# A change to a kernel

A Trainium2 kernel in raw Bass. Each change is traced through the code before it is run; then its result is given, and at the end why.

## The inputs

From the reference program:

~~~python
kernel_name = 'mk_audio_tower_d1_tok_audfeat1024_r4_892d62'
~~~

The reference program's inputs, by name, type and shape:

~~~text
x: float32 [128, 256, 8]
L0_tok_conv_w: float32 [8, 64, 16]
L0_tok_emb_w: float32 [256, 512]
L0_tok_emb_b: float32 [256]
L0_attn_Wq: float32 [256, 256]
L0_attn_bq: float32 [256]
L0_attn_Wl: float32 [256, 64]
L0_attn_bl: float32 [64]
L0_attn_Wk: float32 [64, 256]
L0_attn_bk: float32 [256]
L0_attn_Wv: float32 [64, 256]
L0_attn_bv: float32 [256]
L0_attn_Wo: float32 [256, 256]
L0_attn_bo: float32 [256]
L0_ffn_router_weight: float32 [16, 256]
L0_ffn_e_bias: float32 [16]
L0_ffn_gate_w: float32 [16, 128, 256]
L0_ffn_up_w: float32 [16, 128, 256]
L0_ffn_down_w: float32 [16, 256, 128]
L0_ffn_sh_gate_w: float32 [256, 256]
L0_ffn_sh_up_w: float32 [256, 256]
L0_ffn_sh_down_w: float32 [256, 256]
~~~

## The kernel

This version passes the check below. Parts that the changes do not touch are left out, as marked.

~~~python
from contextlib import ExitStack
import concourse.bass as bass
from concourse import mybir
F32 = mybir.dt.float32
F32R = mybir.dt.float32r
ALU = mybir.AluOpType
ACT = mybir.ActivationFunctionType
AX_X = mybir.AxisListType.X
P = 128
TOK = 2048
SEQ = 16
D = 256
KD = D // P
CH = 512
NCH = TOK // CH
NT = CH // P
Q = 32
NQ = P // Q
NB = 2 * NQ * NT * 2
NE = 16
NSH = 2
NU = NE + NSH
NGRP, TOPG, TOPK = 4, 2, 4
EPG = NE // NGRP
SCALE = 16 ** -0.5
ROUTE_SCALE = 2.5
EPS = 1e-5
C_BQ, C_BL, C_BK, C_BV, C_EVEN, C_ODD, NCOL = 0, 2, 3, 5, 7, 8, 9
W_Q, W_L, W_K, W_V, W_O, W_R, W_END = 0, 512, 768, 1024, 1280, 1792, 1824
STEPS = 17
ROUTE_OPS = 25
def tower(nc, x_t, tok_w, attn_w, ffn_w, cols, rows, tri, ident, out_t):
    at = {"end": (nc.sbuf_base + 63) // 64 * 64}
    def sb(name, shape, dt=F32, over=None):
        size = 4
        for n in shape[1:]:
# ... lines 37 to 43 left out
    with ExitStack() as ctx:
        def sem(name):
            return ctx.enter_context(nc.semaphore(name))
        def pair(name):
            return sem(name + "0"), sem(name + "1")
        def psum(name, shape):
            return ctx.enter_context(nc.psum_tensor(name, shape, F32))
# ... lines 51 to 62 left out
        row = sb("row", [P, 2 * D + NE])
        tri_s = sb("tri_s", [P, NE * NE + NGRP * NGRP])
# ... lines 65 to 73 left out
        of = sb("of", [P, KD, CH], over="xn")
# ... lines 75 to 84 left out
        comb_hl = sb("comb_hl", [P, NT, 2 * NE], F32R)
# ... lines 86 to 90 left out
        rt = sb("rt", [P, 4, NT * NE])
        rg = sb("rg", [P, 10, NT * NGRP])
# ... lines 93 to 110 left out
        fw_h_done, fw_l_done = sem("fw_h_done"), sem("fw_l_done")
# ... lines 112 to 123 left out
        lg_mm, lg_sb, lg_tr, lg_tok, lg_exp = (sem(x) for x in ("lg_mm", "lg_sb", "lg_tr", "lg_tok", "lg_exp"))
# ... lines 125 to 129 left out
        w_mm, down = sem("w_mm"), sem("down")
        po_free = sem("po_free")
        out_sb, stored = sem("out_sb"), sem("stored")
        block = ctx.enter_context(nc.Block())
        def par(c):
            return c % 2
        def bc(ap, n):
            return ap.unsqueeze(len(ap.shape)).to_broadcast([*ap.shape, n])
        def value(eng, n):
            return n if isinstance(n, int) else eng.snap(n)
        def grouped(ap):
            return ap.rearrange("p (b t n) -> p b t n", b=NQ, t=NT)
        def by_group(ap):
            return ap.rearrange("p (t b n) -> p b t n", b=NQ, t=NT)
        @block.sync
        def _(sp):
# ... lines 146 to 150 left out
            def load_x(c, first=False):
                if not first:
                    sp.wait_ge(h0_mm, c)
                sp.dma_start(x_s[:, :], x_t[:, bass.ds(c * CH, CH)]).then_inc(x_in, 16)
            def store(c):
                sp.wait_ge(out_sb, c + 1)
                sp.dma_start(out_t[:, :, bass.ds(c * CH, CH)], out_s[:, :, :]).then_inc(stored, 16)
# ... lines 158 to 160 left out
            sp.dma_start(row[:, :], rows).then_inc(small_in, 16)
            sp.dma_start(ident_s[:, :], ident).then_inc(small_in, 16)
            sp.dma_start(tri_s[:, :], tri).then_inc(small_in, 16)
            sp.dma_start(aw_s[:, :], attn_w).then_inc(aw_in, 16)
            for u in range(NU):
                load_expert(u)
            with sp.Fori(0, NCH - 1) as c:
                load_x(c + 1)
                store(c)
            store(NCH - 1)
            sp.wait_ge(stored, 16 * NCH)
        @block.tensor
        def _(pe):
# ... lines 174 to 181 left out
            def transpose_xn(i):
                for k in range(KD):
                    for t in range(NT):
                        last = pe.transpose(pre[:, k, t * P:(t + 1) * P], xn[:, t, k * P:(k + 1) * P], ident_s[:, :])
                last.then_inc(xn_tr[i], 1)
            def prefix(s, c, first=False):
# ... lines 188 to 192 left out
                    for t in range(NT):
                        last = pe.matmul(pre_tok[:, t, :], x_s[:, t * P:(t + 1) * P], w_tok[:, :], start=True, stop=True)
                    last.then_inc(h0_mm, 1)
                if s == 1:
                    pe.wait_ge(ln_xn[0], c + 1)
                    transpose_xn(0)
                if s == 2:
                    pe.wait_ge(xn_hi[0], c + 1)
                    pe.wait_ge(xn_lo[0], c + 1)
                    x = [lambda k, i=i: xnt[:, i, k, :] for i in range(2)]
# ... lines 203 to 205 left out
                    last.then_inc(q_mm, 1)
                    w = [lambda k, a=a: a[:, W_L + k * P:W_L + k * P + P] for a in (aw_h, aw_l)]
                    split_mm(pre[:, 2, :], w, x, range(KD), range(KD), True, True).then_inc(lat_mm, 1)
                if s == 3:
                    pe.wait_ge(lat_l, c + 1)
                    k_half(c, 0)
                    pe.wait_ge(q_done, c + 1)
                    for t in range(NT):
                        for i, w in enumerate((aw_h, aw_l)):
                            last = pe.matmul(pre_tok[:, t, :], s1[:, t * P:(t + 1) * P], w[:, W_V:W_V + D], start=i == 0, stop=i == 1)
                    last.then_inc(v_mm, 1)
                if s == 4:
                    pe.wait_ge(k_even[0], c + 1)
                    pe.wait_ge(k_odd[0], c + 1)
                    k_half(c, 1)
                if s in (5, 6):
                    m = s - 5
                    n = value(pe, c + 1)
                    pe.wait_ge(tok_in, 16)
                    pe.wait_ge(k_even[m], n)
# ... lines 226 to 238 left out
                        if g % 2 == 0:
                            last.then_inc(sc_row[m][g // 2], 1)
                    last.then_inc(sc_mm[m], 1)
                if s in (8, 9):
                    m = s - 8
                    n = value(pe, c + 1)
                    pe.wait_ge(tok_in, 16)
                    pe.wait_ge(pt_done if m == 0 else o_done[0], n)
# ... lines 247 to 257 left out
                        if b % 2 == 0:
                            last.then_inc(pv_row[m][b // 2], 1)
                    last.then_inc(pv_mm[m], 1)
                if s == 10:
                    for m in range(KD):
                        pe.wait_ge(o_hi[m], c + 1)
                        pe.wait_ge(o_lo[m], c + 1)
# ... lines 265 to 270 left out
                                last = pe.matmul(pre_tok[:, t, :], o[b](m), w[a](m), start=i == 0, stop=i == 5)
                                i += 1
                    last.then_inc(wo_mm, 1)
                if s == 12:
                    pe.wait_ge(ln_xn[1], c + 1)
                    transpose_xn(1)
                if s == 13:
                    pe.wait_ge(xn_hi[1], c + 1)
                    pe.wait_ge(xn_lo[1], c + 1)
                    pe.wait_ge(rw_done, 1)
                    for k in range(KD):
                        pe.matmul(pre[:, 2, :], rw_hl[:, k, :], xn2[:, par(c), 0, k, :], start=k == 0, stop=False)
                    for k in range(KD):
                        last = pe.matmul(pre[:, 2, :], rw_h[:, k, :], xn2[:, par(c), 1, k, :], start=False, stop=k == KD - 1)
                    last.then_inc(lg_mm, 1)
                if s == 14:
                    n = value(pe, c + 1)
                    pe.wait_ge(tok_in, 16)
                    pe.wait_ge(lg_sb, n)
                    for t in range(NT):
                        last = pe.transpose(pre[:, 2, t * 32:t * 32 + 32], tmp[0:32, t * P:(t + 1) * P], ident_s[0:32, 0:32])
                    last.then_inc(lg_tr, 1)
                if s == 16:
                    n = value(pe, ROUTE_OPS * (c + 1))
                    pe.wait_ge(tok_in, 16)
                    pe.wait_ge(route, n)
# ... lines 297 to 299 left out
            def k_half(c, m):
                for i, w in enumerate((aw_h, aw_l)):
                    last = pe.matmul(pre[:, 2, :], w[:, W_K + m * P:W_K + m * P + P], s1[:, :], start=i == 0, stop=i == 1)
                last.then_inc(k_mm[m], 1)
            def residual(c):
                pe.wait_ge(po_free, c + 1)
                pe.wait_ge(h1_done, c + 1)
                for k in range(KD):
                    for t in range(NT):
                        last = pe.matmul(po[:, k, t * P:(t + 1) * P], hres[:, t, k * P:(k + 1) * P], ident_s[:, :],
                                         is_transpose=True, start=t == 0, stop=False, skip_group_check=True)
                last.then_inc(res_mm, 1)
# ... lines 312 to 338 left out
            def down_mm(c, u):
                pe.wait_ge(h_hi, c * NU + u + 1)
                pe.wait_ge(h_lo, c * NU + u + 1)
                for k in range(KD):
                    for i, (w, x) in enumerate(((ffn_h, hh), (ffn_h, hl), (ffn_l, hh))):
                        last = pe.matmul(po[:, k, :], w[:, u, 2 * D + k * P:2 * D + k * P + P], x[:, u % 2, :],
                                         start=False, stop=u == NU - 1 and i == 2, skip_group_check=True)
                last.then_inc(down, 1)
# ... lines 347 to 351 left out
            pe.wait_ge(wtok_done, 1)
            pe.wait_ge(small_in, 64)
            for s in range(STEPS):
                if s == 2:
                    pe.wait_ge(aw_h_done, 1)
                    pe.wait_ge(aw_l_done, 1)
                prefix(s, 0, first=True)
            residual(0)
            for u in range(NU):
                expert(0, u, first=True)
            down_mm(0, NU - 1)
            for s in range(STEPS):
                prefix(s, 1)
            with pe.Fori(1, NCH - 1) as c:
                residual(c)
                for u in range(NU):
                    expert(c, u)
                down_mm(c, NU - 1)
                for s in range(STEPS):
                    prefix(s, c + 1)
            residual(NCH - 1)
            for u in range(NU):
                expert(NCH - 1, u)
            down_mm(NCH - 1, NU - 1)
        @block.scalar
        def _(act):
            def prefix(s, c, first=False):
                if s in (1, 12):
                    i = int(s == 12)
                    act.wait_ge(xn_tr[i], c + 1)
                    dst = xnt[:, 0, :, :] if i == 0 else xn2[:, par(c), 0, :, :]
                    act.activation(dst, pre[:, 0:2, :], ACT.Copy).then_inc(xn_hi[i], 1)
                if s == 2:
                    act.wait_ge(q_mm, c + 1)
                    if not first:
                        act.wait_ge(stored, 16 * c)
                    for m in range(KD):
                        last = act.activation(q_t[:, m, :], pre[:, m, :], ACT.Identity, bias=bq_s[:, m:m + 1], scale=SCALE)
                    last.then_inc(q_done, 1)
                    act.wait_ge(lat_f, c + 1)
                    act.activation(s1[:, :], tmp[:, :], ACT.Copy).then_inc(lat_h, 1)
                if s == 3:
                    k_even_heads(c, 0)
                    act.wait_ge(v_mm, c + 1)
                    act.activation(v_s[:, :, :], pre_tok, ACT.Copy).then_inc(v_done, 1)
                if s == 4:
                    k_even_heads(c, 1)
                if s in (5, 6):
                    m = s - 5
                    act.wait_ge(sc_mm[m], c + 1)
                    if m == 1:
                        act.wait_ge(sc_done[0], c + 1)
                    act.activation(tmp[:, :].rearrange("p (n j) -> p n j", j=SEQ), pre_blk[:, :, 0:SEQ], ACT.Identity, bias=0.0, scale=even)\
                       .then_inc(sc_t[m], 1)
                if s == 7:
                    act.wait_ge(sm_sub, c + 1)
                    act.activation(sd[:, :, :], sd[:, :, :], ACT.Exp).then_inc(sm_exp, 1)
                if s in (8, 9):
                    m = s - 8
                    act.wait_ge(pv_mm[m], c + 1)
                    if m == 1:
                        act.wait_ge(o_done[0], c + 1)
                    act.activation(tmp[:, :].rearrange("p (n j) -> p n j", j=Q), pre_blk[:, 1::2, :], ACT.Identity,
                                   bias=col[:, C_BV + m:C_BV + m + 1], scale=odd).then_inc(pv_t[m], 1)
                    act.wait_ge(o_done[m], c + 1)
                    act.activation(by_group(oht[:, 0, m, :]), grouped(of[:, m, :]), ACT.Copy).then_inc(o_hi[m], 1)
                if s == 13:
                    act.wait_ge(lg_mm, c + 1)
                    act.activation(tmp[0:32, :], pre[0:32, 2, :], ACT.Copy).then_inc(lg_sb, 1)
                if s == 14:
                    act.wait_ge(lg_tr, c + 1)
                    act.activation(rt[:, 0:2, :].rearrange("p a n -> p (a n)"), pre[:, 2, 0:NT * 32], ACT.Copy).then_inc(lg_tok, 1)
                    act.wait_ge(route, ROUTE_OPS * c + 1)
                    act.activation(rt[:, 3, :], rt[:, 2, :], ACT.Exp, scale=-1.0).then_inc(lg_exp, 1)
                if s == 16:
                    act.wait_ge(comb_tr, c + 1)
                    act.activation(comb_t[:, par(c), :], pre[0:32, 2, :], ACT.Copy).then_inc(comb_done, 1)
            def k_even_heads(c, m):
                act.wait_ge(k_odd[m], c + 1)
                act.activation(keo[:, m, 0, :], pre[:, 2, :], ACT.Identity, bias=bk_e[:, m:m + 1], scale=even).then_inc(k_even[m], 1)
            def expert(c, u):
                act.wait_ge(g_mm, c * NU + u + 1)
                act.activation(sg[:, :], pg[:, :], ACT.Silu).then_inc(silu, 1)
                act.wait_ge(weighted, c * NU + u + 1)
                if u >= 2:
                    act.wait_ge(down, c * NU + u - 1)
                act.activation(hh[:, u % 2, :], h_s[:, u % 2, :], ACT.Copy).then_inc(h_hi, 1)
            def split_high(u):
                act.wait_ge(ffn_in[u % 2], 16 * (u // 2 + 1))
                act.activation(ffn_h[:, u, :], stage[:, u % 2, :], ACT.Copy).then_inc(fw_h_done, 1)
# ... lines 442 to 448 left out
                prefix(s, 0, first=True)
                if s + 4 < NU:
                    split_high(s + 4)
            for u in range(STEPS + 4, NU):
                split_high(u)
            for u in range(NU):
                expert(0, u)
            for s in range(STEPS):
                prefix(s, 1)
            with act.Fori(1, NCH - 1) as c:
                for u in range(NU):
                    expert(c, u)
                for s in range(STEPS):
                    prefix(s, c + 1)
            for u in range(NU):
                expert(NCH - 1, u)
        @block.vector
        def _(dve):
            def norm_stats(i, c):
                for t in range(NT):
                    last = dve.bn_stats(bn[:, t, :], hres[:, t, :])
                last.then_inc(ln_bn[i], 1)
                n = value(dve, c + 1)
                dve.wait_ge(small_in, 64)
                dve.wait_ge(ln_bn[i], n)
                for t in range(NT):
                    last = dve.bn_aggr(mv[:, t, :], bn[:, t, :])
                last.then_inc(ln_mv[i], 1)
            def norm_apply(i, c):
                dve.wait_ge(ln_rs[i], c + 1)
                for t in range(NT):
                    last = dve.tensor_scalar(xn[:, t, :], hres[:, t, :], mv[:, t, 0:1], rstd[:, 2, t:t + 1], ALU.subtract, ALU.mult)
                last.then_inc(ln_xn[i], 1)
            def prefix(s, c, first=False):
                if s == 0:
                    dve.wait_ge(h0_mm, c + 1)
                    if not first:
                        dve.wait_ge(res_mm, c)
                    dve.tensor_tensor(hres[:, :, :], pre_tok, row[:, 0:D].unsqueeze(1).to_broadcast([P, NT, D]), ALU.add).then_inc(h0_sum, 1)
                    dve.wait_ge(h0_sum, c + 1)
                    dve.tensor_scalar(hres[:, :, :], hres[:, :, :], 0.0, None, ALU.max).then_inc(h0_done, 1)
                    dve.wait_ge(h0_done, c + 1)
                    norm_stats(0, c)
                    norm_apply(0, c)
                if s in (1, 12):
                    i = int(s == 12)
                    dve.wait_ge(xn_hi[i], c + 1)
                    hi, lo = (xnt[:, j, :, :] if i == 0 else xn2[:, par(c), j, :, :] for j in range(2))
                    dve.tensor_tensor(lo, pre[:, 0:2, :], hi.bitcast(F32), ALU.subtract).then_inc(xn_lo[i], 1)
                if s == 2:
                    dve.wait_ge(lat_mm, c + 1)
                    dve.tensor_scalar(tmp[:, :], pre[:, 2, :], col[:, C_BL:C_BL + 1], None, ALU.add).then_inc(lat_f, 1)
                    dve.wait_ge(lat_h, c + 1)
                    dve.tensor_tensor(s1[64:128, :], tmp[64:128, :], s1[64:128, :].bitcast(F32), ALU.subtract).then_inc(lat_l, 1)
                if s in (3, 4):
                    m = s - 3
                    dve.wait_ge(k_mm[m], c + 1)
                    dve.tensor_scalar(keo[:, m, 1, :], pre[:, 2, :], col[:, C_BK + m:C_BK + m + 1], odd, ALU.add, ALU.mult).then_inc(k_odd[m], 1)
                if s in (5, 6):
                    m = s - 5
                    dve.wait_ge(sc_t[m], c + 1)
                    dve.scalar_tensor_tensor(sd[:, m * 32:m * 32 + 32, :], pre_blk[:, :, SEQ:Q], odd,
                                             tmp[:, :].rearrange("p (n j) -> p n j", j=SEQ), ALU.mult, ALU.add).then_inc(sc_done[m], 1)
                if s == 7:
                    dve.wait_ge(sc_done[0], c + 1)
                    dve.wait_ge(sc_done[1], c + 1)
                    dve.tensor_reduce(mx[:, :], sd[:, :, :], AX_X, ALU.max).then_inc(sm_max, 1)
                    dve.wait_ge(sm_max, c + 1)
                    dve.tensor_tensor(sd[:, :, :], sd[:, :, :], bc(mx[:, :], SEQ), ALU.subtract).then_inc(sm_sub, 1)
                    dve.wait_ge(sm_exp, c + 1)
                    dve.tensor_reduce(rc[:, 0, :], sd[:, :, :], AX_X, ALU.add).then_inc(sm_sum, 1)
                    dve.wait_ge(sm_sum, c + 1)
                    dve.reciprocal(rc[:, 0, :], rc[:, 0, :]).then_inc(sm_rc, 1)
                    dve.wait_ge(sm_rc, c + 1)
                    dve.tensor_scalar(rc[:, 2, :], rc[:, 0, :], odd, None, ALU.mult)
                    dve.tensor_scalar(rc[:, 1, :], rc[:, 0, :], even, None, ALU.mult).then_inc(sm_r01, 1)
                    dve.wait_ge(sm_r01, c + 1)
                    dve.tensor_tensor(p32[:, :, 0:SEQ], sd[:, :, :], bc(rc[:, 1, :], SEQ), ALU.mult).then_inc(p_even, 1)
                    dve.wait_ge(p_even, c + 1)
                    dve.wait_ge(p_odd, c + 1)
                    dve.transpose(pt[:, :, :].rearrange("p n i -> p (n i)"), p32[:, :, :].rearrange("p n j -> p (n j)")).then_inc(pt_done, 1)
                if s in (8, 9):
                    m = s - 8
                    dve.wait_ge(pv_t[m], c + 1)
                    dve.scalar_tensor_tensor(of[:, m, :].rearrange("p (n j) -> p n j", j=Q), pre_blk[:, 0::2, :], even,
                                             tmp[:, :].rearrange("p (n j) -> p n j", j=Q), ALU.mult, ALU.add).then_inc(o_done[m], 1)
                    dve.wait_ge(o_hi[m], c + 1)
                    dve.tensor_tensor(by_group(oht[:, 1, m, :]), grouped(of[:, m, :]), by_group(oht[:, 0, m, :]).bitcast(F32),
                                      ALU.subtract).then_inc(o_lo[m], 1)
                if s == 10:
                    dve.wait_ge(wo_mm, c + 1)
                    dve.wait_ge(h0_bo, c + 1)
                    dve.tensor_tensor(hres[:, :, :], pre_tok, hres[:, :, :], ALU.add).then_inc(h1_done, 1)
                    dve.wait_ge(h1_done, c + 1)
                    norm_stats(1, c)
                if s == 11:
                    norm_apply(1, c)
                if s == 14:
                    routing(c)
            def routing(c):
                done = [ROUTE_OPS * c]
                def step(ins):
                    done[0] = done[0] + 1
                    ins.then_inc(route, 1)
                    dve.wait_ge(route, done[0])
                z = rt[:, 0:2, :].rearrange("p a n -> p (a n)").rearrange("p (t a e) -> p t a e", t=NT, a=2)
                logit = rt[:, 2, :].rearrange("p (t e) -> p t e", t=NT)
                dve.wait_ge(lg_tok, c + 1)
                step(dve.tensor_tensor(logit, z[:, :, 0, :], z[:, :, 1, :], ALU.add))
                dve.wait_ge(lg_exp, c + 1)
                score, sc, masked = rt[:, 3, :], rt[:, 2, :], rt[:, 0, :]
                step(dve.tensor_scalar(score, rt[:, 3, :], 1.0, None, ALU.add))
                step(dve.reciprocal(score, score))
                step(dve.tensor_tensor(sc.rearrange("p (t e) -> p t e", t=NT), score.rearrange("p (t e) -> p t e", t=NT),
                                       row[:, 2 * D:2 * D + NE].unsqueeze(1).to_broadcast([P, NT, NE]), ALU.add))
                pair = sc.rearrange("p (g a b) -> p g a b", a=2, b=2)
                big = rg[:, 0:2, :].rearrange("p a n -> p (a n)").rearrange("p (g a) -> p g a", a=2)
                small = rg[:, 2:4, :].rearrange("p a n -> p (a n)").rearrange("p (g a) -> p g a", a=2)
                dve.tensor_tensor(big, pair[:, :, :, 0], pair[:, :, :, 1], ALU.max)
                step_pair = dve.tensor_tensor(small, pair[:, :, :, 0], pair[:, :, :, 1], ALU.min)
                step(step_pair)
                dve.tensor_tensor(rg[:, 4, :], big[:, :, 0], big[:, :, 1], ALU.max)
                dve.tensor_tensor(rg[:, 5, :], big[:, :, 0], big[:, :, 1], ALU.min)
                step(dve.tensor_tensor(rg[:, 6, :], small[:, :, 0], small[:, :, 1], ALU.max))
                step(dve.tensor_tensor(rg[:, 7, :], rg[:, 5, :], rg[:, 6, :], ALU.max))
                step(dve.tensor_tensor(rg[:, 8, :], rg[:, 4, :], rg[:, 7, :], ALU.add))
                rank(step, rg[:, 8, :], rg[:, 9, :], NGRP, tri_s[:, NE * NE:NE * NE + NGRP * NGRP])
                step(dve.tensor_scalar(rg[:, 9, :], rg[:, 9, :], float(TOPG), None, ALU.is_lt))
                step(dve.tensor_tensor(masked.rearrange("p (g a) -> p g a", a=EPG), sc.rearrange("p (g a) -> p g a", a=EPG),
                                       bc(rg[:, 9, :], EPG), ALU.mult))
                rank(step, masked, rt[:, 1, :], NE, tri_s[:, 0:NE * NE])
                w = rt[:, 2, :]
                step(dve.scalar_tensor_tensor(w, rt[:, 1, :], float(TOPK), score, ALU.is_lt, ALU.mult))
                tot = rg[:, 0, 0:NT]
                step(dve.tensor_reduce(tot, w.rearrange("p (t e) -> p t e", t=NT), AX_X, ALU.add))
                step(dve.tensor_scalar(tot, tot, 1e-20, None, ALU.add))
                step(dve.reciprocal(tot, tot))
                wt = w.rearrange("p (t e) -> p t e", t=NT)
                step(dve.scalar_tensor_tensor(wt, wt, ROUTE_SCALE, bc(tot, NE), ALU.mult, ALU.mult))
                step(dve.tensor_copy(comb_hl[:, :, 0:NE], wt))
                step(dve.tensor_tensor(comb_hl[:, :, NE:2 * NE], wt, comb_hl[:, :, 0:NE].bitcast(F32), ALU.subtract))
            def rank(step, val, out, n, before):
                r = val.shape[1] // n
                v = val.rearrange("p (r e) -> p r e", e=n)
                mine = v.unsqueeze(3).to_broadcast([P, r, n, n])
                other = v.unsqueeze(2).to_broadcast([P, r, n, n])
                gt, ge = (cmp[:, j, 0:r * n * n].rearrange("p (r e f) -> p r e f", e=n, f=n) for j in range(2))
                dve.tensor_tensor(gt, other, mine, ALU.is_gt)
                step(dve.tensor_tensor(ge, other, mine, ALU.is_ge))
                flat = [cmp[:, j, 0:r * n * n].rearrange("p (r f) -> p r f", r=r) for j in range(2)]
                step(dve.tensor_tensor(flat[1], flat[1], before.unsqueeze(1).to_broadcast([P, r, n * n]), ALU.mult))
                step(dve.tensor_tensor(flat[0], flat[0], flat[1], ALU.max))
                step(dve.tensor_reduce(out, cmp[:, 0, 0:r * n * n].rearrange("p (r e) -> p r e", e=n), AX_X, ALU.add))
            def expert(c, u):
# ... lines 603 to 610 left out
                else:
                    dve.tensor_tensor(h_s[:, u % 2, :], sg[:, :], pu[:, :], ALU.mult).then_inc(gated, 1)
                    dve.wait_ge(gated, c * NU + u + 1)
                    dve.wait_ge(w_mm, c * NE + u - NSH + 1)
                    dve.tensor_tensor(h_s[:, u % 2, :], h_s[:, u % 2, :], pw[:, :], ALU.mult).then_inc(weighted, 1)
            def finish(c):
                dve.wait_ge(down, NU * (c + 1))
                dve.tensor_copy(out_s[:, :, :], po[:, :, :]).then_inc(out_sb, 1)
                dve.wait_ge(out_sb, c + 1)
                dve.sem_inc(po_free, 1)
            dve.memset(rstd[:, 3, :], EPS)
# ... lines 622 to 638 left out
                prefix(s, 0, first=True)
            for u in range(NU):
                expert(0, u)
            finish(0)
            for s in range(STEPS):
                prefix(s, 1)
            with dve.Fori(1, NCH - 1) as c:
                for u in range(NU):
                    expert(c, u)
                finish(c)
                for s in range(STEPS):
                    prefix(s, c + 1)
            for u in range(NU):
                expert(NCH - 1, u)
            finish(NCH - 1)
        @block.gpsimd
        def _(pool):
            def rsqrt(i, c):
                pool.wait_ge(ln_mv[i], c + 1)
                pool.tensor_tensor(rstd[:, 0, :], mv[:, :, 1], rstd[:, 3, :], ALU.add).then_inc(ln_var[i], 1)
                pool.wait_ge(ln_var[i], c + 1)
                pool.tensor_tensor(rstd[:, 2, :], rstd[:, 0, :], rstd[:, 1, :], ALU.pow).then_inc(ln_rs[i], 1)
            def prefix(s, c):
                if s == 0:
                    rsqrt(0, c)
                if s == 1:
                    pool.wait_ge(ln_xn[0], c + 1)
                    pool.tensor_tensor(hres[:, :, :], hres[:, :, :], row[:, D:2 * D].unsqueeze(1).to_broadcast([P, NT, D]), ALU.add)\
                        .then_inc(h0_bo, 1)
                if s == 7:
                    pool.wait_ge(sm_r01, c + 1)
                    pool.tensor_tensor(p32[:, :, SEQ:Q], sd[:, :, :], bc(rc[:, 2, :], SEQ), ALU.mult).then_inc(p_odd, 1)
                if s == 10:
                    rsqrt(1, c)
            def expert(c, u):
                pool.wait_ge(h_hi, c * NU + u + 1)
                if u >= 2:
                    pool.wait_ge(down, c * NU + u - 1)
                pool.tensor_tensor(hl[:, u % 2, :], h_s[:, u % 2, :], hh[:, u % 2, :].bitcast(F32), ALU.subtract).then_inc(h_lo, 1)
            def split_low(u):
                pool.wait_ge(fw_h_done, u + 1)
                pool.tensor_tensor(ffn_l[:, u, :], stage[:, u % 2, :], ffn_h[:, u, :].bitcast(F32), ALU.subtract).then_inc(fw_l_done, 1)
# ... lines 681 to 685 left out
                prefix(s, 0)
                if s + 4 < NU:
                    split_low(s + 4)
            for u in range(STEPS + 4, NU):
                split_low(u)
            for u in range(NU):
                expert(0, u)
            for s in range(STEPS):
                prefix(s, 1)
            with pool.Fori(1, NCH - 1) as c:
                for u in range(NU):
                    expert(c, u)
                for s in range(STEPS):
                    prefix(s, c + 1)
            for u in range(NU):
                expert(NCH - 1, u)
def kernel(**inputs):
# ... lines 703 to 706 left out
    C, F, PER = g["L0_tok_conv_w"].shape
# ... lines 708 to 734 left out
    args = [nc.dram_tensor(n, a.shape, F32, kind="ExternalInput").ap() for n, a in arrays.items()]
    out = nc.dram_tensor("out_t", (D, TOK), F32, kind="ExternalOutput").ap()
# ... lines 737 to 740 left out
~~~

## The check

Each version is built for the chip and then run in the instruction-level simulator with its race detector on. The run must end, and the outputs must be finite and agree with the reference within bounds. A version can fail by a data race, a semaphore race, a deadlock, NaN or inf, wrong values, a read of memory that it has not written, or a refusal by the build. The simulator fills memory that was never written with NaN and refuses most reads of bytes that still belong to an earlier tile. The race detector takes semaphore waits and drains, with what follows from them, as order. Queue order serves between TensorE's matmuls and transposes, except in the row-tile case below; on another engine it does not order a compute instruction's write after an earlier compute instruction's read, whatever the distance. It also counts as data races, when nothing orders them, two engines on one PSUM bank and 32-partition quadrant, reads included; two matmuls from different row tiles of one tiling mode into one bank and quadrant; and two Pool instructions in which different Q7 cores both read or both write the same 16 partitions, the cores being counted from each operand's start partition. A wait on an engine's compute instruction covers its earlier compute instructions. Most reads of SBUF or PSUM bytes last written under another tensor's name are refused, padding included.

## Change 1, to the kernel above

~~~diff
--- before.py
+++ after.py
@@ -27,8 +27,11 @@
 EPS = 1e-5
 C_BQ, C_BL, C_BK, C_BV, C_EVEN, C_ODD, NCOL = 0, 2, 3, 5, 7, 8, 9
 W_Q, W_L, W_K, W_V, W_O, W_R, W_END = 0, 512, 768, 1024, 1280, 1792, 1824
-STEPS = 17
+STEPS = 22
+SLOTS = [[0], [1, 2], [3], [4], [5], [6], [7], [8], [9], [10], [11], [12], [13], [14, 15], [16, 17], [18], [19], [20]]
+LAST = STEPS - 1
 ROUTE_OPS = 25
+ROUTE_AT = (0, 1, 14, 18)
 def tower(nc, x_t, tok_w, attn_w, ffn_w, cols, rows, tri, ident, out_t):
     at = {"end": (nc.sbuf_base + 63) // 64 * 64}
     def sb(name, shape, dt=F32, over=None):
@@ -164,9 +167,11 @@
             sp.dma_start(aw_s[:, :], attn_w).then_inc(aw_in, 16)
             for u in range(NU):
                 load_expert(u)
-            with sp.Fori(0, NCH - 1) as c:
-                load_x(c + 1)
+            load_x(1)
+            with sp.Fori(0, NCH - 2) as c:
+                load_x(c + 2)
                 store(c)
+            store(NCH - 2)
             store(NCH - 1)
             sp.wait_ge(stored, 16 * NCH)
         @block.tensor
@@ -193,10 +198,10 @@
                     for t in range(NT):
                         last = pe.matmul(pre_tok[:, t, :], x_s[:, t * P:(t + 1) * P], w_tok[:, :], start=True, stop=True)
                     last.then_inc(h0_mm, 1)
-                if s == 1:
+                if s == 2:
                     pe.wait_ge(ln_xn[0], c + 1)
                     transpose_xn(0)
-                if s == 2:
+                if s == 3:
                     pe.wait_ge(xn_hi[0], c + 1)
                     pe.wait_ge(xn_lo[0], c + 1)
                     x = [lambda k, i=i: xnt[:, i, k, :] for i in range(2)]
@@ -206,7 +211,7 @@
                     last.then_inc(q_mm, 1)
                     w = [lambda k, a=a: a[:, W_L + k * P:W_L + k * P + P] for a in (aw_h, aw_l)]
                     split_mm(pre[:, 2, :], w, x, range(KD), range(KD), True, True).then_inc(lat_mm, 1)
-                if s == 3:
+                if s == 4:
                     pe.wait_ge(lat_l, c + 1)
                     k_half(c, 0)
                     pe.wait_ge(q_done, c + 1)
@@ -214,12 +219,12 @@
                         for i, w in enumerate((aw_h, aw_l)):
                             last = pe.matmul(pre_tok[:, t, :], s1[:, t * P:(t + 1) * P], w[:, W_V:W_V + D], start=i == 0, stop=i == 1)
                     last.then_inc(v_mm, 1)
-                if s == 4:
+                if s == 5:
                     pe.wait_ge(k_even[0], c + 1)
                     pe.wait_ge(k_odd[0], c + 1)
                     k_half(c, 1)
-                if s in (5, 6):
-                    m = s - 5
+                if s in (6, 7):
+                    m = s - 6
                     n = value(pe, c + 1)
                     pe.wait_ge(tok_in, 16)
                     pe.wait_ge(k_even[m], n)
@@ -239,8 +244,8 @@
                         if g % 2 == 0:
                             last.then_inc(sc_row[m][g // 2], 1)
                     last.then_inc(sc_mm[m], 1)
-                if s in (8, 9):
-                    m = s - 8
+                if s in (11, 12):
+                    m = s - 11
                     n = value(pe, c + 1)
                     pe.wait_ge(tok_in, 16)
                     pe.wait_ge(pt_done if m == 0 else o_done[0], n)
@@ -258,7 +263,7 @@
                         if b % 2 == 0:
                             last.then_inc(pv_row[m][b // 2], 1)
                     last.then_inc(pv_mm[m], 1)
-                if s == 10:
+                if s == 13:
                     for m in range(KD):
                         pe.wait_ge(o_hi[m], c + 1)
                         pe.wait_ge(o_lo[m], c + 1)
@@ -271,10 +276,10 @@
                                 last = pe.matmul(pre_tok[:, t, :], o[b](m), w[a](m), start=i == 0, stop=i == 5)
                                 i += 1
                     last.then_inc(wo_mm, 1)
-                if s == 12:
+                if s == 15:
                     pe.wait_ge(ln_xn[1], c + 1)
                     transpose_xn(1)
-                if s == 13:
+                if s == 16:
                     pe.wait_ge(xn_hi[1], c + 1)
                     pe.wait_ge(xn_lo[1], c + 1)
                     pe.wait_ge(rw_done, 1)
@@ -283,14 +288,14 @@
                     for k in range(KD):
                         last = pe.matmul(pre[:, 2, :], rw_h[:, k, :], xn2[:, par(c), 1, k, :], start=False, stop=k == KD - 1)
                     last.then_inc(lg_mm, 1)
-                if s == 14:
+                if s == 17:
                     n = value(pe, c + 1)
                     pe.wait_ge(tok_in, 16)
                     pe.wait_ge(lg_sb, n)
                     for t in range(NT):
                         last = pe.transpose(pre[:, 2, t * 32:t * 32 + 32], tmp[0:32, t * P:(t + 1) * P], ident_s[0:32, 0:32])
                     last.then_inc(lg_tr, 1)
-                if s == 16:
+                if s == LAST:
                     n = value(pe, ROUTE_OPS * (c + 1))
                     pe.wait_ge(tok_in, 16)
                     pe.wait_ge(route, n)
@@ -352,62 +357,68 @@
             pe.wait_ge(wtok_done, 1)
             pe.wait_ge(small_in, 64)
             for s in range(STEPS):
-                if s == 2:
+                if s == 3:
                     pe.wait_ge(aw_h_done, 1)
                     pe.wait_ge(aw_l_done, 1)
                 prefix(s, 0, first=True)
             residual(0)
             for u in range(NU):
                 expert(0, u, first=True)
+                for s in SLOTS[u]:
+                    prefix(s, 1)
             down_mm(0, NU - 1)
-            for s in range(STEPS):
-                prefix(s, 1)
             with pe.Fori(1, NCH - 1) as c:
                 residual(c)
                 for u in range(NU):
                     expert(c, u)
+                    if u == 0:
+                        prefix(LAST, c)
+                    for s in SLOTS[u]:
+                        prefix(s, c + 1)
                 down_mm(c, NU - 1)
-                for s in range(STEPS):
-                    prefix(s, c + 1)
             residual(NCH - 1)
             for u in range(NU):
                 expert(NCH - 1, u)
+                if u == 0:
+                    prefix(LAST, NCH - 1)
             down_mm(NCH - 1, NU - 1)
         @block.scalar
         def _(act):
-            def prefix(s, c, first=False):
-                if s in (1, 12):
-                    i = int(s == 12)
+            def prefix(s, c, first=False, early=False):
+                if s in (2, 15):
+                    i = int(s == 15)
                     act.wait_ge(xn_tr[i], c + 1)
+                    if early:
+                        act.wait_ge(fw_l_done, NU)
                     dst = xnt[:, 0, :, :] if i == 0 else xn2[:, par(c), 0, :, :]
                     act.activation(dst, pre[:, 0:2, :], ACT.Copy).then_inc(xn_hi[i], 1)
-                if s == 2:
+                if s == 3:
                     act.wait_ge(q_mm, c + 1)
-                    if not first:
-                        act.wait_ge(stored, 16 * c)
+                    if not (first or early):
+                        act.wait_ge(stored, 16 * (c - 1))
                     for m in range(KD):
                         last = act.activation(q_t[:, m, :], pre[:, m, :], ACT.Identity, bias=bq_s[:, m:m + 1], scale=SCALE)
                     last.then_inc(q_done, 1)
                     act.wait_ge(lat_f, c + 1)
                     act.activation(s1[:, :], tmp[:, :], ACT.Copy).then_inc(lat_h, 1)
-                if s == 3:
+                if s == 4:
                     k_even_heads(c, 0)
                     act.wait_ge(v_mm, c + 1)
                     act.activation(v_s[:, :, :], pre_tok, ACT.Copy).then_inc(v_done, 1)
-                if s == 4:
+                if s == 5:
                     k_even_heads(c, 1)
-                if s in (5, 6):
-                    m = s - 5
+                if s in (6, 7):
+                    m = s - 6
                     act.wait_ge(sc_mm[m], c + 1)
                     if m == 1:
                         act.wait_ge(sc_done[0], c + 1)
                     act.activation(tmp[:, :].rearrange("p (n j) -> p n j", j=SEQ), pre_blk[:, :, 0:SEQ], ACT.Identity, bias=0.0, scale=even)\
                        .then_inc(sc_t[m], 1)
-                if s == 7:
+                if s == 8:
                     act.wait_ge(sm_sub, c + 1)
                     act.activation(sd[:, :, :], sd[:, :, :], ACT.Exp).then_inc(sm_exp, 1)
-                if s in (8, 9):
-                    m = s - 8
+                if s in (11, 12):
+                    m = s - 11
                     act.wait_ge(pv_mm[m], c + 1)
                     if m == 1:
                         act.wait_ge(o_done[0], c + 1)
@@ -415,15 +426,15 @@
                                    bias=col[:, C_BV + m:C_BV + m + 1], scale=odd).then_inc(pv_t[m], 1)
                     act.wait_ge(o_done[m], c + 1)
                     act.activation(by_group(oht[:, 0, m, :]), grouped(of[:, m, :]), ACT.Copy).then_inc(o_hi[m], 1)
-                if s == 13:
+                if s == 16:
                     act.wait_ge(lg_mm, c + 1)
                     act.activation(tmp[0:32, :], pre[0:32, 2, :], ACT.Copy).then_inc(lg_sb, 1)
-                if s == 14:
+                if s == 17:
                     act.wait_ge(lg_tr, c + 1)
                     act.activation(rt[:, 0:2, :].rearrange("p a n -> p (a n)"), pre[:, 2, 0:NT * 32], ACT.Copy).then_inc(lg_tok, 1)
                     act.wait_ge(route, ROUTE_OPS * c + 1)
                     act.activation(rt[:, 3, :], rt[:, 2, :], ACT.Exp, scale=-1.0).then_inc(lg_exp, 1)
-                if s == 16:
+                if s == LAST:
                     act.wait_ge(comb_tr, c + 1)
                     act.activation(comb_t[:, par(c), :], pre[0:32, 2, :], ACT.Copy).then_inc(comb_done, 1)
             def k_even_heads(c, m):
@@ -449,19 +460,21 @@
                 prefix(s, 0, first=True)
                 if s + 4 < NU:
                     split_high(s + 4)
-            for u in range(STEPS + 4, NU):
-                split_high(u)
             for u in range(NU):
                 expert(0, u)
-            for s in range(STEPS):
-                prefix(s, 1)
+                for s in SLOTS[u]:
+                    prefix(s, 1, early=True)
             with act.Fori(1, NCH - 1) as c:
                 for u in range(NU):
                     expert(c, u)
-                for s in range(STEPS):
-                    prefix(s, c + 1)
+                    if u == 0:
+                        prefix(LAST, c)
+                    for s in SLOTS[u]:
+                        prefix(s, c + 1)
             for u in range(NU):
                 expert(NCH - 1, u)
+                if u == 0:
+                    prefix(LAST, NCH - 1)
         @block.vector
         def _(dve):
             def norm_stats(i, c):
@@ -489,32 +502,34 @@
                     dve.tensor_scalar(hres[:, :, :], hres[:, :, :], 0.0, None, ALU.max).then_inc(h0_done, 1)
                     dve.wait_ge(h0_done, c + 1)
                     norm_stats(0, c)
+                if s == 1:
                     norm_apply(0, c)
-                if s in (1, 12):
-                    i = int(s == 12)
+                if s in (2, 15):
+                    i = int(s == 15)
                     dve.wait_ge(xn_hi[i], c + 1)
                     hi, lo = (xnt[:, j, :, :] if i == 0 else xn2[:, par(c), j, :, :] for j in range(2))
                     dve.tensor_tensor(lo, pre[:, 0:2, :], hi.bitcast(F32), ALU.subtract).then_inc(xn_lo[i], 1)
-                if s == 2:
+                if s == 3:
                     dve.wait_ge(lat_mm, c + 1)
                     dve.tensor_scalar(tmp[:, :], pre[:, 2, :], col[:, C_BL:C_BL + 1], None, ALU.add).then_inc(lat_f, 1)
                     dve.wait_ge(lat_h, c + 1)
                     dve.tensor_tensor(s1[64:128, :], tmp[64:128, :], s1[64:128, :].bitcast(F32), ALU.subtract).then_inc(lat_l, 1)
-                if s in (3, 4):
-                    m = s - 3
+                if s in (4, 5):
+                    m = s - 4
                     dve.wait_ge(k_mm[m], c + 1)
                     dve.tensor_scalar(keo[:, m, 1, :], pre[:, 2, :], col[:, C_BK + m:C_BK + m + 1], odd, ALU.add, ALU.mult).then_inc(k_odd[m], 1)
-                if s in (5, 6):
-                    m = s - 5
+                if s in (6, 7):
+                    m = s - 6
                     dve.wait_ge(sc_t[m], c + 1)
                     dve.scalar_tensor_tensor(sd[:, m * 32:m * 32 + 32, :], pre_blk[:, :, SEQ:Q], odd,
                                              tmp[:, :].rearrange("p (n j) -> p n j", j=SEQ), ALU.mult, ALU.add).then_inc(sc_done[m], 1)
-                if s == 7:
+                if s == 8:
                     dve.wait_ge(sc_done[0], c + 1)
                     dve.wait_ge(sc_done[1], c + 1)
                     dve.tensor_reduce(mx[:, :], sd[:, :, :], AX_X, ALU.max).then_inc(sm_max, 1)
                     dve.wait_ge(sm_max, c + 1)
                     dve.tensor_tensor(sd[:, :, :], sd[:, :, :], bc(mx[:, :], SEQ), ALU.subtract).then_inc(sm_sub, 1)
+                if s == 9:
                     dve.wait_ge(sm_exp, c + 1)
                     dve.tensor_reduce(rc[:, 0, :], sd[:, :, :], AX_X, ALU.add).then_inc(sm_sum, 1)
                     dve.wait_ge(sm_sum, c + 1)
@@ -524,69 +539,70 @@
                     dve.tensor_scalar(rc[:, 1, :], rc[:, 0, :], even, None, ALU.mult).then_inc(sm_r01, 1)
                     dve.wait_ge(sm_r01, c + 1)
                     dve.tensor_tensor(p32[:, :, 0:SEQ], sd[:, :, :], bc(rc[:, 1, :], SEQ), ALU.mult).then_inc(p_even, 1)
+                if s == 10:
                     dve.wait_ge(p_even, c + 1)
                     dve.wait_ge(p_odd, c + 1)
                     dve.transpose(pt[:, :, :].rearrange("p n i -> p (n i)"), p32[:, :, :].rearrange("p n j -> p (n j)")).then_inc(pt_done, 1)
-                if s in (8, 9):
-                    m = s - 8
+                if s in (11, 12):
+                    m = s - 11
                     dve.wait_ge(pv_t[m], c + 1)
                     dve.scalar_tensor_tensor(of[:, m, :].rearrange("p (n j) -> p n j", j=Q), pre_blk[:, 0::2, :], even,
                                              tmp[:, :].rearrange("p (n j) -> p n j", j=Q), ALU.mult, ALU.add).then_inc(o_done[m], 1)
                     dve.wait_ge(o_hi[m], c + 1)
                     dve.tensor_tensor(by_group(oht[:, 1, m, :]), grouped(of[:, m, :]), by_group(oht[:, 0, m, :]).bitcast(F32),
                                       ALU.subtract).then_inc(o_lo[m], 1)
-                if s == 10:
+                if s == 13:
                     dve.wait_ge(wo_mm, c + 1)
                     dve.wait_ge(h0_bo, c + 1)
                     dve.tensor_tensor(hres[:, :, :], pre_tok, hres[:, :, :], ALU.add).then_inc(h1_done, 1)
                     dve.wait_ge(h1_done, c + 1)
                     norm_stats(1, c)
-                if s == 11:
+                if s == 14:
                     norm_apply(1, c)
-                if s == 14:
-                    routing(c)
-            def routing(c):
-                done = [ROUTE_OPS * c]
+                if s in (17, 18, 19, 20):
+                    routing(s, c)
+            def routing(s, c):
+                done = [ROUTE_OPS * c + ROUTE_AT[s - 17]]
                 def step(ins):
                     done[0] = done[0] + 1
                     ins.then_inc(route, 1)
                     dve.wait_ge(route, done[0])
-                z = rt[:, 0:2, :].rearrange("p a n -> p (a n)").rearrange("p (t a e) -> p t a e", t=NT, a=2)
-                logit = rt[:, 2, :].rearrange("p (t e) -> p t e", t=NT)
-                dve.wait_ge(lg_tok, c + 1)
-                step(dve.tensor_tensor(logit, z[:, :, 0, :], z[:, :, 1, :], ALU.add))
-                dve.wait_ge(lg_exp, c + 1)
-                score, sc, masked = rt[:, 3, :], rt[:, 2, :], rt[:, 0, :]
-                step(dve.tensor_scalar(score, rt[:, 3, :], 1.0, None, ALU.add))
-                step(dve.reciprocal(score, score))
-                step(dve.tensor_tensor(sc.rearrange("p (t e) -> p t e", t=NT), score.rearrange("p (t e) -> p t e", t=NT),
-                                       row[:, 2 * D:2 * D + NE].unsqueeze(1).to_broadcast([P, NT, NE]), ALU.add))
-                pair = sc.rearrange("p (g a b) -> p g a b", a=2, b=2)
-                big = rg[:, 0:2, :].rearrange("p a n -> p (a n)").rearrange("p (g a) -> p g a", a=2)
-                small = rg[:, 2:4, :].rearrange("p a n -> p (a n)").rearrange("p (g a) -> p g a", a=2)
-                dve.tensor_tensor(big, pair[:, :, :, 0], pair[:, :, :, 1], ALU.max)
-                step_pair = dve.tensor_tensor(small, pair[:, :, :, 0], pair[:, :, :, 1], ALU.min)
-                step(step_pair)
-                dve.tensor_tensor(rg[:, 4, :], big[:, :, 0], big[:, :, 1], ALU.max)
-                dve.tensor_tensor(rg[:, 5, :], big[:, :, 0], big[:, :, 1], ALU.min)
-                step(dve.tensor_tensor(rg[:, 6, :], small[:, :, 0], small[:, :, 1], ALU.max))
-                step(dve.tensor_tensor(rg[:, 7, :], rg[:, 5, :], rg[:, 6, :], ALU.max))
-                step(dve.tensor_tensor(rg[:, 8, :], rg[:, 4, :], rg[:, 7, :], ALU.add))
-                rank(step, rg[:, 8, :], rg[:, 9, :], NGRP, tri_s[:, NE * NE:NE * NE + NGRP * NGRP])
-                step(dve.tensor_scalar(rg[:, 9, :], rg[:, 9, :], float(TOPG), None, ALU.is_lt))
-                step(dve.tensor_tensor(masked.rearrange("p (g a) -> p g a", a=EPG), sc.rearrange("p (g a) -> p g a", a=EPG),
-                                       bc(rg[:, 9, :], EPG), ALU.mult))
-                rank(step, masked, rt[:, 1, :], NE, tri_s[:, 0:NE * NE])
-                w = rt[:, 2, :]
-                step(dve.scalar_tensor_tensor(w, rt[:, 1, :], float(TOPK), score, ALU.is_lt, ALU.mult))
-                tot = rg[:, 0, 0:NT]
-                step(dve.tensor_reduce(tot, w.rearrange("p (t e) -> p t e", t=NT), AX_X, ALU.add))
-                step(dve.tensor_scalar(tot, tot, 1e-20, None, ALU.add))
-                step(dve.reciprocal(tot, tot))
-                wt = w.rearrange("p (t e) -> p t e", t=NT)
-                step(dve.scalar_tensor_tensor(wt, wt, ROUTE_SCALE, bc(tot, NE), ALU.mult, ALU.mult))
-                step(dve.tensor_copy(comb_hl[:, :, 0:NE], wt))
-                step(dve.tensor_tensor(comb_hl[:, :, NE:2 * NE], wt, comb_hl[:, :, 0:NE].bitcast(F32), ALU.subtract))
+                score, sc, masked, w = rt[:, 3, :], rt[:, 2, :], rt[:, 0, :], rt[:, 2, :]
+                def by_tile(ap):
+                    return ap.rearrange("p (t e) -> p t e", t=NT)
+                if s == 17:
+                    z = rt[:, 0:2, :].rearrange("p a n -> p (a n)").rearrange("p (t a e) -> p t a e", t=NT, a=2)
+                    dve.wait_ge(lg_tok, c + 1)
+                    step(dve.tensor_tensor(by_tile(sc), z[:, :, 0, :], z[:, :, 1, :], ALU.add))
+                if s == 18:
+                    dve.wait_ge(lg_exp, c + 1)
+                    step(dve.tensor_scalar(score, score, 1.0, None, ALU.add))
+                    step(dve.reciprocal(score, score))
+                    step(dve.tensor_tensor(by_tile(sc), by_tile(score), row[:, 2 * D:2 * D + NE].unsqueeze(1).to_broadcast([P, NT, NE]), ALU.add))
+                    pairs = sc.rearrange("p (g a b) -> p g a b", a=2, b=2)
+                    big, small = (rg[:, j:j + 2, :].rearrange("p a n -> p (a n)").rearrange("p (g a) -> p g a", a=2) for j in (0, 2))
+                    dve.tensor_tensor(big, pairs[:, :, :, 0], pairs[:, :, :, 1], ALU.max)
+                    step(dve.tensor_tensor(small, pairs[:, :, :, 0], pairs[:, :, :, 1], ALU.min))
+                    dve.tensor_tensor(rg[:, 4, :], big[:, :, 0], big[:, :, 1], ALU.max)
+                    dve.tensor_tensor(rg[:, 5, :], big[:, :, 0], big[:, :, 1], ALU.min)
+                    step(dve.tensor_tensor(rg[:, 6, :], small[:, :, 0], small[:, :, 1], ALU.max))
+                    step(dve.tensor_tensor(rg[:, 7, :], rg[:, 5, :], rg[:, 6, :], ALU.max))
+                    step(dve.tensor_tensor(rg[:, 8, :], rg[:, 4, :], rg[:, 7, :], ALU.add))
+                    rank(step, rg[:, 8, :], rg[:, 9, :], NGRP, tri_s[:, NE * NE:NE * NE + NGRP * NGRP])
+                    step(dve.tensor_scalar(rg[:, 9, :], rg[:, 9, :], float(TOPG), None, ALU.is_lt))
+                    step(dve.tensor_tensor(masked.rearrange("p (g a) -> p g a", a=EPG), sc.rearrange("p (g a) -> p g a", a=EPG),
+                                           bc(rg[:, 9, :], EPG), ALU.mult))
+                if s == 19:
+                    rank(step, masked, rt[:, 1, :], NE, tri_s[:, 0:NE * NE])
+                if s == 20:
+                    step(dve.scalar_tensor_tensor(w, rt[:, 1, :], float(TOPK), score, ALU.is_lt, ALU.mult))
+                    tot = rg[:, 0, 0:NT]
+                    step(dve.tensor_reduce(tot, by_tile(w), AX_X, ALU.add))
+                    step(dve.tensor_scalar(tot, tot, 1e-20, None, ALU.add))
+                    step(dve.reciprocal(tot, tot))
+                    step(dve.scalar_tensor_tensor(by_tile(w), by_tile(w), ROUTE_SCALE, bc(tot, NE), ALU.mult, ALU.mult))
+                    step(dve.tensor_copy(comb_hl[:, :, 0:NE], by_tile(w)))
+                    step(dve.tensor_tensor(comb_hl[:, :, NE:2 * NE], by_tile(w), comb_hl[:, :, 0:NE].bitcast(F32), ALU.subtract))
             def rank(step, val, out, n, before):
                 r = val.shape[1] // n
                 v = val.rearrange("p (r e) -> p r e", e=n)
@@ -613,8 +629,10 @@
                     dve.wait_ge(gated, c * NU + u + 1)
                     dve.wait_ge(w_mm, c * NE + u - NSH + 1)
                     dve.tensor_tensor(h_s[:, u % 2, :], h_s[:, u % 2, :], pw[:, :], ALU.mult).then_inc(weighted, 1)
-            def finish(c):
+            def finish(c, last=False):
                 dve.wait_ge(down, NU * (c + 1))
+                if last:
+                    dve.wait_ge(stored, 16 * (NCH - 1))
                 dve.tensor_copy(out_s[:, :, :], po[:, :, :]).then_inc(out_sb, 1)
                 dve.wait_ge(out_sb, c + 1)
                 dve.sem_inc(po_free, 1)
@@ -639,18 +657,18 @@
                 prefix(s, 0, first=True)
             for u in range(NU):
                 expert(0, u)
+                for s in SLOTS[u]:
+                    prefix(s, 1)
             finish(0)
-            for s in range(STEPS):
-                prefix(s, 1)
             with dve.Fori(1, NCH - 1) as c:
                 for u in range(NU):
                     expert(c, u)
+                    for s in SLOTS[u]:
+                        prefix(s, c + 1)
                 finish(c)
-                for s in range(STEPS):
-                    prefix(s, c + 1)
             for u in range(NU):
                 expert(NCH - 1, u)
-            finish(NCH - 1)
+            finish(NCH - 1, last=True)
         @block.gpsimd
         def _(pool):
             def rsqrt(i, c):
@@ -665,10 +683,10 @@
                     pool.wait_ge(ln_xn[0], c + 1)
                     pool.tensor_tensor(hres[:, :, :], hres[:, :, :], row[:, D:2 * D].unsqueeze(1).to_broadcast([P, NT, D]), ALU.add)\
                         .then_inc(h0_bo, 1)
-                if s == 7:
+                if s == 9:
                     pool.wait_ge(sm_r01, c + 1)
                     pool.tensor_tensor(p32[:, :, SEQ:Q], sd[:, :, :], bc(rc[:, 2, :], SEQ), ALU.mult).then_inc(p_odd, 1)
-                if s == 10:
+                if s == 13:
                     rsqrt(1, c)
             def expert(c, u):
                 pool.wait_ge(h_hi, c * NU + u + 1)
@@ -686,17 +704,15 @@
                 prefix(s, 0)
                 if s + 4 < NU:
                     split_low(s + 4)
-            for u in range(STEPS + 4, NU):
-                split_low(u)
             for u in range(NU):
                 expert(0, u)
-            for s in range(STEPS):
-                prefix(s, 1)
+                for s in SLOTS[u]:
+                    prefix(s, 1)
             with pool.Fori(1, NCH - 1) as c:
                 for u in range(NU):
                     expert(c, u)
-                for s in range(STEPS):
-                    prefix(s, c + 1)
+                    for s in SLOTS[u]:
+                        prefix(s, c + 1)
             for u in range(NU):
                 expert(NCH - 1, u)
 def kernel(**inputs):
~~~

### Trace

1. The hunks, in order.
 - Constants: STEPS 17→22; SLOTS, LAST=21 and ROUTE_AT are new.
 - SP: `load_x(1)` is hoisted, the loop loads c+2 and stores c, and `store(NCH - 2)` is added (x_s, out_s, x_in, stored).
 - PE: step renumbering; steps 0–20 of chunk c+1 go between experts of chunk c; step LAST of chunk c goes after expert(c,0) (pre, po, comb_hl).
 - ACT: the same slots; new `early` wait on fw_l_done; the stored wait becomes `16 * (c - 1)` (q_t, xnt, xn2, comb_t).
 - DVE: norm_apply, softmax and routing are cut into steps; `finish` gains `last`.
 - Pool: renumbering and slots (hres, rstd, p32). Empty `range(STEPS + 4, NU)` loops are dropped.

2. Do the slots cover every step? SLOTS has 18 entries, equal to NU = 16+2. They list 0..20 once, ascending. Chunk 0 runs 0..21 in the prologue. Chunk 1 runs 0..20 under expert(0,u) and its step 21 in the loop at c=1. Chunk 2 likewise at c=2. Chunk 3's step 21 comes in the tail after expert(3,0). DVE and Pool have no step 21. The dropped split loops were range(21,18), already empty, and s+4<18 still covers u=4..17.

3. Route counts. Step 17 makes 1. Step 18: add, reciprocal, bias, small, rg6, rg7, rg8 (7), rank 4, is_lt, mask = 13, reaching 14. Step 19: rank 4, reaching 18. Step 20: 7, reaching 25. ROUTE_AT (0,1,14,18) and ROUTE_OPS agree. ACT's `route, ROUTE_OPS * c + 1` is met by step 17 in the same slot, and lg_exp is consumed in slot 15.

4. SP against the others, NCH=4. load_x(1) needs h0_mm 1 (prologue). Trip 0: load_x(2) needs h0_mm 2, made in slot 0 under expert(0,0); store(0) needs out_sb 1. Trip 1: load_x(3) needs h0_mm 3, made in slot 0 of chunk 1; then store(1). Then store(2) and store(3). ACT step 3 of chunk 2 needs stored 16, from store(0), which sits behind load_x(2); that is already released. Chunk 3 needs stored 32, behind load_x(3), released by slot 0 of chunk 1. No cycle appears.

5. Is out_s overwritten while a store still reads it? finish(1): ACT step 3 of chunk 2 waited stored 16, q_done carries that to PE, and `dve.wait_ge(down, NU * (c + 1))` carries it to DVE. finish(2): stored 32 likewise. finish(3) has no prefix beneath it, and `dve.wait_ge(stored, 16 * (NCH - 1))` = 48 covers store(2). Two stores are never in flight on stored, so each threshold has a single meaning.

6. The old stored wait before the q_t write suggests that q_t and out_s share bytes; their declarations are left out. If so: q_t of c+1 is written after stored 16c, PE reads it at steps 6 and 7, and finish(c) writes out_s only after down 18(c+1), which PE issues later than those reads. The `early` case has no store to wait for, as chunk 1 is written before finish(0).

7. The `early` wait on fw_l_done 18 suggests storage shared with stage, perhaps xn2's second half. The last Pool read of stage is split_low(17); it follows fw_h_done, hence ACT's own reads, and all stage loads. DVE's xn_lo follows xn_hi. Pool finishes its splits in the prologue, so the wait is satisfiable.

8. PSUM pre. Step 0 of c+1 writes banks 0 and 1; the last readers were xn_hi[1] and xn_lo[1], which PE awaited at step 16. LAST writes bank 2 after route 25(c+1); the ACT reader of bank 2 at step 17 precedes that through lg_tok. The next bank 2 write is lat at step 3, after `pe.wait_ge(xn_hi[0], c + 1)`, an ACT instruction later than the comb_t copy. The experts use pg, pu, pw and po, so no bank is newly shared in the printed lines.

9. hres. residual(c) reads it at the start of the trip. DVE step 0 of c+1 waits `res_mm, c` with its own c, so residual(c) is complete. xn's norm_apply(1) write and PE's reads lie before the same wait. Pool's bias add is followed by `dve.wait_ge(h0_bo, c + 1)` at step 13.

10. Could the removed gap between expert(c,17) and expert(c+1,0) leave h buffers unprotected, since ACT and Pool wait down only for u>=2? ACT at u=0 waits g_mm of the new chunk, issued by PE after down_mm(c,17). Pool waits h_hi, behind that. For h_s, DVE's finish(c) waits the last down, which followed h_lo and h_hi of u=17. All three are covered.

11. comb_hl: step 20 of c+1 rewrites it after LAST of c read it. ACT awaited comb_tr in LAST, later made lg_tok, and DVE awaited lg_tok. comb_t and xn2 alternate by par, so chunk c+1's writes avoid chunk c's half. rt, rg and tmp are touched only by prefix steps, in unchanged relative order.

12. Could slots deadlock? DVE step 9 needs exp, which ACT issues in slot 7, before expert 8. Pool's p_odd in slot 8 needs sm_r01 from slot 8; DVE step 10 follows in slot 9. Pool rsqrt(1) in slot 12 needs step 13's stats, also slot 12; step 14 follows in slot 13. Step 1 gets ln_rs from slot 0. Each producer is in the same or an earlier slot.

13. Does PE's expert await comb_done before LAST runs? Those lines are left out. DVE consumes w_mm only for u>=NSH=2, and LAST comes right after u=0, so the printed order fits; the unseen wait's place stays unknown.

14. Tiles of other buffers laid over each other are also in omitted lines. Visible sharing is `of` over xn, both prefix-only and still ordered by wo_mm before norm_apply(1).

15. Operands: no engine change is introduced; Pool still has no PSUM operand, and no allocation grows. The Trainium skill's PSUM page makes bank and quadrant the unit of collision, and step 8 respects it.

16. Weighing: no printed line yields a fault. The riskiest new access is finish's out_s write beside q_t and the stores, closed by `act.wait_ge(stored, 16 * (c - 1))` and, in the last chunk, `dve.wait_ge(stored, 16 * (NCH - 1))`. The forecast is a pass, with residual risk in the omitted overlays and the comb_done wait.

Verdict before the run: it passes the check (chance of passing: 80 in 100).

### Result

The version passed the check.

## Why change 1 passed

A near version failed with a data race:

~~~text
RaceCondition: Single-core race (core 0)
WRITE(out_s_66) without proper synchronization with prior op READ(out_s_66) that updates stored to 48, but this WRITE only waited on stored >= 32. The prior op is SDMA packets on HWDGE queue of SP (qSPDynamicHW) engines 0,1,2,3,4,5,6,7,8,9,10,11,12,13,14,15 (#30 on engine 0).
Prior Instruction I-182 :  SP DMACopy wait:S[out_sb]>=3 out=[dt.float32@out_t_set+1024:[[2048, 128], [262144, 2], [1, 512]]] in=[dt.float32@out_s_66_set:[[1024, 128], [512, 2], [1, 512]]] queue=qSPDynamicHW mode=Copy oob_is_err=True cce_op=AluOpType.bypass single_packet=False ant_dge_precooked=True  update:S[stored]+=16
[cut]
~~~

From that version to this one:

~~~diff
--- before.py
+++ after.py
@@ -630,6 +630,8 @@
                     dve.wait_ge(w_mm, c * NE + u - NSH + 1)
                     dve.tensor_tensor(h_s[:, u % 2, :], h_s[:, u % 2, :], pw[:, :], ALU.mult).then_inc(weighted, 1)
-            def finish(c):
+            def finish(c, last=False):
                 dve.wait_ge(down, NU * (c + 1))
+                if last:
+                    dve.wait_ge(stored, 16 * (NCH - 1))
                 dve.tensor_copy(out_s[:, :, :], po[:, :, :]).then_inc(out_sb, 1)
                 dve.wait_ge(out_sb, c + 1)
@@ -667,5 +669,5 @@
             for u in range(NU):
                 expert(NCH - 1, u)
-            finish(NCH - 1)
+            finish(NCH - 1, last=True)
         @block.gpsimd
         def _(pool):
~~~

`out_s` is one buffer that `finish(c)` writes and `store(c)` reads. Before the change, chunk 3's prefix ran `act.wait_ge(stored, 16 * c)`, that is 48, ahead of `finish(3)`. Now that prefix runs among chunk 2's experts and waits only `16 * (c - 1)`, that is 32.

That wait still serves the middle chunks. `finish(1)` needs 16, which ACT awaits for chunk 2, and `finish(2)` needs 32, which it awaits for chunk 3. `q_done` carries each to PE and `down` carries it to DVE. During the last chunk's experts only step `LAST` of that chunk runs, on PE and ACT, with no printed wait on `stored`, so nothing inherited covers `store(2)`, which takes `stored` to 48. `finish(NCH - 1, last=True)` supplies it with `dve.wait_ge(stored, 16 * (NCH - 1))`.

The near version differs only in those lines, and its message gives the same figures: the read of `out_s_66` "updates stored to 48", while the write "only waited on stored >= 32". The named DMA waits `S[out_sb]>=3`, which is `store(2)`. The part of the message shown does not print the writing instruction; the added wait stands only before the `tensor_copy` in `finish(3)`, and with it the race is gone, so that copy is the write.

The rule comes from the message and the DMA page: a wait that stops short of a DMA's full completion count does not by itself show that the DMA is done with its bytes.

On a chip. No chip run of this version is shown, and a pass in the simulator leaves that open.

The trace in hindsight. The forecast was right. Step 5 decided it: 16 for `finish(1)`, 32 for `finish(2)` and an explicit 48 for `finish(3)`, and the near version's message confirms the 32 against 48. One remark in step 5 is false as worded: `finish(3)` does have a prefix step beneath it, `prefix(LAST, NCH - 1)`, as step 2 says; that step has no printed wait on `stored`, so the conclusion stands.

Steps 6 and 7 rest on guessed overlays, `q_t` with `out_s` and `xn2` with `stage`. Steps 13 and 14 rest on left-out lines, and step 8's bank split rests on unprinted declarations. The pass settles for the simulator that the unseen `comb_done` wait neither deadlocks nor races under the new order and that the unseen overlays cause no refused read; it does not show that the guessed overlays exist.

To carry over. When a software-pipelining change moves a prefix one chunk earlier and lowers its wait on a store, recompute which wait covers each reuse of the store's source buffer, and check the last chunk separately, where no later prefix carries the wait.
